# A change to a kernel

A Trainium2 kernel in Tile for eight cores. Each change is traced through the code before it is run; then its result is given, and at the end why.

## The inputs

From the reference program:

~~~python
kernel_name = 'mk_vit_tower_d1_tok_img1024_r4_2910c6'
~~~

The reference program's inputs, by name, type and shape, before any split over the cores:

~~~text
x: bfloat16 [32, 512, 256, 4]
L0_tok_weight: bfloat16 [256, 4]
L0_tok_weighted_sum: bfloat16 [256, 256]
L0_attn_Wq: bfloat16 [256, 256]
L0_attn_bq: bfloat16 [256]
L0_attn_Wk: bfloat16 [256, 256]
L0_attn_bk: bfloat16 [256]
L0_attn_Wv: bfloat16 [256, 256]
L0_attn_bv: bfloat16 [256]
L0_attn_Wo: bfloat16 [256, 256]
L0_attn_bo: bfloat16 [256]
L0_attn_Wpk: bfloat16 [256, 256]
L0_attn_bpk: bfloat16 [256]
L0_attn_Wpq: bfloat16 [256, 256]
L0_attn_bpq: bfloat16 [256]
L0_attn_rel_emb: bfloat16 [128, 256]
L0_attn_ln_g: bfloat16 [256]
L0_attn_ln_b: bfloat16 [256]
L0_ffn_router_w: bfloat16 [256, 8]
L0_ffn_router_b: bfloat16 [8]
L0_ffn_w1: bfloat16 [8, 256, 1024]
L0_ffn_b1: bfloat16 [8, 1024]
L0_ffn_w2: bfloat16 [8, 1024, 256]
L0_ffn_b2: bfloat16 [8, 256]
~~~

## The kernel

This version passes the check below. Parts that the changes do not touch are left out, as marked.

~~~python
import math
import numpy as np
import ml_dtypes
import concourse.bass as bass
from concourse.kernels.custom_comms import mesh
from concourse import mybir
F32 = mybir.dt.float32
BF = mybir.dt.bfloat16
U32 = mybir.dt.uint32
ALU = mybir.AluOpType
ACTF = mybir.ActivationFunctionType
AX = mybir.AxisListType
NPBF = ml_dtypes.bfloat16
GROUP = [list(range(8))]
def input_shard_spec():
    return {
        "x": (("core_a", "core_b", "hbm"), None, None, None),
        "L0_ffn_w1": (("core_a", "core_b", "hbm"), None, None),
        "L0_ffn_b1": (("core_a", "core_b", "hbm"), None),
        "L0_ffn_w2": (("core_a", "core_b", "hbm"), None, None),
        "L0_ffn_b2": (("core_a", "core_b", "hbm"), None),
    }
def _bucket(r):
    a = abs(r)
    if a <= 32:
        b = r
    else:
        b = (math.ceil(math.log(a / 32) / math.log(127 / 32) * 31 - 1e-5) + 32) * (1 if r > 0 else -1)
    return min(127, max(0, b + 64))
# ... lines 30 to 54 left out
def rstd(nc, t):
    nc.scalar.activation(out=t[:], in_=t[:], func=ACTF.Ln)
    nc.scalar.activation(out=t[:], in_=t[:], func=ACTF.Exp, scale=-0.5)
class K:
    pass
def load_consts(tc, k, pool, sp):
# ... lines 61 to 64 left out
    for group, where in (({"ident": ident}, pool), (early, sp), (cs, pool)):
        w = sum(v.shape[1] for v in group.values())
        t = where.tile([128, w], BF, name="c_" + next(iter(group)))
# ... lines 68 to 75 left out
    k.idf = pool.tile([128, 128], F32, name="c_idf")
    nc.gpsimd.tensor_copy(k.idf[:], k.ident)
def load_weights(tc, k, ins, pool):
    nc = tc.nc
    for n in ("Wq", "Wk", "Wv", "Wo", "Wpk", "Wpq"):
        t = pool.tile([128, 2, 256], BF, name="w_" + n)
        nc.gpsimd.dma_start(out=t[:], in_=ins["L0_attn_" + n][:, :].rearrange("(a p) f -> p a f", p=128))
        setattr(k, n, t)
def setup_tables(tc, k, ins, keep, sp):
    nc = tc.nc
    V = nc.vector
    if True:
        pp = k.pp
        rel = sp.tile([128, 256], BF, name="rel")
        nc.scalar.dma_start(out=rel[:], in_=ins["L0_attn_rel_emb"][:, :])
        bc = {}
        for n in ("ln_g", "ln_b", "bpk", "bpq"):
            t = sp.tile([128, 256], BF, name="bc_" + n)
            nc.scalar.dma_start(out=t[:], in_=ins["L0_attn_" + n][:].partition_broadcast(128))
            bc[n] = t
        st = sp.tile([128, 6], F32, name="st")
        mv = sp.tile([128, 2], F32, name="mv")
        V.bn_stats(out=st[:], in_=rel[:])
        V.bn_aggr(out=mv[:], in_=st[:])
        rs = sp.tile([128, 1], F32, name="rs")
        V.tensor_scalar(out=rs[:], in0=mv[:, 1:2], scalar1=1e-5, scalar2=None, op0=ALU.add)
        rstd(nc, rs)
        re0 = sp.tile([128, 256], F32, name="re0")
        V.tensor_scalar(out=re0[:], in0=rel[:], scalar1=mv[:, 0:1], scalar2=rs[:], op0=ALU.subtract, op1=ALU.mult)
        V.tensor_tensor(out=re0[:], in0=re0[:], in1=bc["ln_g"][:], op=ALU.mult)
        re = sp.tile([128, 256], BF, name="re")
        V.tensor_tensor(out=re[:], in0=re0[:], in1=bc["ln_b"][:], op=ALU.add)
        yield
        pt = pp.tile([128, 4, 256], BF, name="pt", tag="sm")
        for a in range(2):
            nc.tensor.transpose(pt[:, 0, a * 128:(a + 1) * 128], re[:, a * 128:(a + 1) * 128], k.ident)
        reT = sp.tile([128, 256], BF, name="reT")
        V.tensor_copy(reT[:], pt[:, 0, :])
        P = {}
        for n in ("pk", "pq"):
            yield
            ps = pp.tile([128, 256], F32, name="ps_" + n, tag="sm")
            W = k.Wpk if n == "pk" else k.Wpq
            for a in range(2):
                nc.tensor.matmul(ps[:], reT[:, a * 128:(a + 1) * 128], W[:, a, :], start=(a == 0), stop=(a == 1))
            t = sp.tile([128, 256], BF, name="t_" + n)
            V.tensor_tensor(out=t[:], in0=ps[:], in1=bc["b" + n][:], op=ALU.add)
            P[n] = t
        k.tabX = nc.dram_tensor("tabX", [256, 512], BF)
        k.tabY = nc.dram_tensor("tabY", [16, 32, 512], BF)
        zr = sp.tile([128, 16, 136], BF, name="zr")
# ... lines 127 to 130 left out
        k.pds = [[nc.dram_tensor(f"pd{i}_{t}", [4, 128, 512], BF) for t in range(4)] for i in range(3)]
        dpk = sp.tile([128, 2], F32, name="dpk")
        for n, g, dram in (("pk", k.gx, k.tabX), ("pq", k.gy, k.tabY)):
            for a in range(2):
                yield
                ps = pp.tile([128, 512], F32, name="ps_tab", tag="sm")
                nc.tensor.matmul(ps[:], P[n][:, a * 128:(a + 1) * 128], g[:], start=True, stop=True)
                t = sp.tile([128, 512], BF, name="t_tab", bufs=2)
# ... lines 139 to 145 left out
        cols = sp.tile([128, 2, 3, 8], BF, name="cols")
        yield
        ps2 = pp.tile([128, 2, 2], F32, name="ps2", tag="sm")
        for a in range(2):
            nc.tensor.matmul(ps2[:, a, :], P["pq"][:, a * 128:(a + 1) * 128], k.e2, start=True, stop=True)
        pq2 = sp.tile([128, 2, 2], F32, name="pq2")
# ... lines 152 to 156 left out
        k.WqE = keep.tile([128, 2, 16, 32], BF, name="WqE")
        k.WkE = keep.tile([128, 2, 16, 32], BF, name="WkE")
# ... lines 159 to 161 left out
        for W, E, lo, hi in ((k.Wq, k.WqE, 0, 1), (k.Wk, k.WkE, 1, 3)):
# ... lines 163 to 165 left out
            wT = sp.tile([128, 2, 256], BF, name="wT" + nm)
            yield
            pt = pp.tile([128, 4, 256], BF, name="pt", tag="sm")
# ... lines 169 to 173 left out
            pe = pp.tile([128, 2, 16, 3], F32, name="pe", tag="sm")
# ... lines 175 to 181 left out
        bcol = sp.tile([128, 2, 2], BF, name="bcol")
# ... lines 183 to 185 left out
        pd = pp.tile([1, 3, 16, 4], F32, name="pd", tag="sm")
# ... lines 187 to 195 left out
        brow = sp.tile([128, 16, 4, 32], F32, name="brow")
        nc.scalar.dma_start(out=brow[0:96:32].rearrange("v h r d -> v (h r d)"), in_=bc0[:, :])
        brb = sp.tile([1, 2, 256], BF, name="brb")
# ... lines 199 to 206 left out
        bd = nc.dram_tensor("bext_rows", [48, 128], F32)
        nc.sync.dma_start(out=bd[:, :].rearrange("(v a) b -> v (a b)", v=3), in_=brow[0:96:32].rearrange("v h r d -> v (h r d)"))
        k.bext = keep.tile([128, 48], F32, name="bext")
        brt = sp.tile([48, 128], F32, name="brt")
# ... lines 211 to 215 left out
        pb = pp.tile([128, 48], F32, name="pb", tag="sm")
        nc.tensor.transpose(pb[:], brt[:], k.idf[0:48, 0:48])
        V.tensor_copy(k.bext[:], pb[:])
        k.rowm = keep.tile([128, 2], F32, name="rowm")
# ... lines 220 to 222 left out
        k.ksc = keep.tile([128, 2], F32, name="ksc")
# ... lines 224 to 228 left out
        k.WoP = keep.tile([128, 8, 256], BF, name="WoP")
        for b in range(4):
            nc.sync.dma_start(out=k.WoP[32 * b:32 * b + 32, :, :], in_=ins["L0_attn_Wo"][:, :].rearrange("(i r) o -> r i o", r=32))
        bvb = sp.tile([128, 2, 2], BF, name="bvb")
# ... lines 233 to 235 left out
        po = pp.tile([128, 2], F32, name="po", tag="sm")
# ... lines 237 to 239 left out
        k.bo2 = keep.tile([128, 2], F32, name="bo2")
        V.tensor_tensor(out=k.bo2[:], in0=po[:], in1=bvb[:, 1, :], op=ALU.add)
# ... lines 242 to 244 left out
def put_values(nc, k, t, pv):
    src = pv[:].rearrange("p u (i o d) -> p u i o d", o=2, d=16)
    dst = k.Va[:, t:t + 2, :, :].rearrange("p u (i o) r -> p u i o r", o=2)
    for o in range(2):
        nc.scalar.copy(dst[:, :, :, o, 16 * o:16 * o + 16], src[:, :, :, o, :])
def tok_stage(tc, k, ins, sp, side):
    nc = tc.nc
    V = nc.vector
    T = nc.tensor
    pp = k.pp
    wd = sp.tile([128, 2, 4], F32, name="wd")
    V.tensor_copy(wd[:], k.wdb[:])
    wsT = sp.tile([128, 2, 256], BF, name="wsT")
# ... lines 258 to 260 left out
    def trans(c, n):
        if n == 0:
            xts[c] = sp.tile([128, 2, 4, 512], BF, name="xT", bufs=2)
        i, d = n // 4, n % 4
        if d % 2 == 0:
            pxs[c] = pp.tile([128, 1024], BF, name="px", bufs=2)
# ... lines 267 to 276 left out
    def mix(c, u):
        a, d = u // 4, u % 4
        cs = slice(c * 512, (c + 1) * 512)
        ph = pp.tile([128, 512], F32, name="ph", bufs=3)
        for i in range(2):
            T.matmul(ph[:], wsT[:, i, a * 128:(a + 1) * 128], xts[c][:, i, d, :], start=(i == 0), stop=(i == 1))
        if d == 0:
            nc.scalar.activation(out=k.hT[:, a, cs], in_=ph[:], func=ACTF.Copy, scale=wd[:, a, 0:1])
        else:
            V.scalar_tensor_tensor(out=k.hT[:, a, cs], in0=ph[:], scalar=wd[:, a, d:d + 1], in1=k.hT[:, a, cs], op0=ALU.mult, op1=ALU.add)
    def norm(c):
        cs = slice(c * 512, (c + 1) * 512)
        hb = sp.tile([128, 2, 512], BF, name="hb", bufs=2)
        sq = sp.tile([128, 2, 512], BF, name="sq", bufs=2)
        pm = pp.tile([128, 512], F32, name="pm")
        p2 = pp.tile([128, 512], F32, name="p2", tag="p2")
# ... lines 293 to 298 left out
        ms = sp.tile([128, 512], F32, name="ms", bufs=2)
        m2 = sp.tile([128, 512], F32, name="m2", bufs=2)
        nc.scalar.copy(ms[:], pm[:])
        nc.scalar.activation(out=m2[:], in_=pm[:], func=ACTF.Square)
        V.scalar_tensor_tensor(out=m2[:], in0=p2[:], scalar=1e-5, in1=m2[:], op0=ALU.add, op1=ALU.subtract)
        rstd(nc, m2)
        for a in range(2):
            xc = sp.tile([128, 512], F32, name="xc", bufs=2)
            nc.gpsimd.tensor_tensor(out=xc[:], in0=k.hT[:, a, cs], in1=ms[:], op=ALU.subtract)
            V.tensor_tensor(out=k.xh[:, a, cs], in0=xc[:], in1=m2[:], op=ALU.mult)
    def values(c, t):
        pv = pp.tile([128, 2, 256], F32, name="pv", tag="p2")
        for u in range(2):
            for a in range(2):
                o = c * 512 + (t + u) * 128
                T.matmul(pv[:, u, :], k.xh[:, a, o:o + 128], k.Wv[:, a, :], start=(a == 0), stop=(a == 1), skip_group_check=True)
        put_values(nc, k, c * 4 + t, pv)
    with tc.manual_schedule(engines={mybir.EngineType.PE}):
        pw = pp.tile([128, 1024], BF, name="px", bufs=2)
# ... lines 318 to 337 left out
def attention(tc, k, mode="plain", flag=None):
    nc = tc.nc
    V = nc.vector
    T = nc.tensor
# ... lines 342 to 344 left out
    with tc.sbuf_pool(name="atts", bufs=1) as sp, tc.psum_pool(name="attp", bufs=1) as pp:
        def project(W, h):
            p = pp.tile([128, 512], F32, name="prep")
            for a in range(2):
                for b in range(4):
                    T.matmul(p[32 * b:32 * b + 32, :], W[:, a, h, :], k.xh[:, a, b * 512:(b + 1) * 512], start=(a == 0), stop=(a == 1), skip_group_check=True)
            return p
        def prep_q(h, st):
            pq = project(k.WqE, h)
            st.qs = sp.tile([128, 512], BF, name="qs", bufs=4)
            nc.scalar.activation(out=st.qs[:], in_=pq[:], func=ACTF.Identity, bias=k.bext[:, h:h + 1])
            if mode == "shift":
                for b in range(4):
                    nc.sync.dma_start(out=st.qs[32 * b + 19:32 * b + 21, :], in_=k.mq[h, :, b, :])
            dram = qd[h]
            nc.sync.dma_start(out=dram[:, :, :].rearrange("r b t -> b r t"), in_=st.qs[:])
            k.later.append(lambda: spread_q(h, st))
        def spread_q(h, st):
            rep = sp.tile([128, 4, 512], BF, name="rep", bufs=2)
            a0 = qd[h][:, :, :]
            nc.sync.dma_start(out=rep[:].rearrange("p b t -> p (b t)"), in_=bass.AP(tensor=a0.tensor, offset=0, ap=[[0, 8], [2048, 16], [1, 2048]]))
            st.Qd = sp.tile([128, 4, 512], BF, name="dgq", bufs=3)
            m = k.rmask
            mb = bass.AP(tensor=m.tensor, offset=m.offset, ap=[list(m.ap[0]), [0, 64], [1, 8]])
            for b in range(4):
                eng = V if h == 0 and b > 0 else nc.gpsimd
                eng.tensor_tensor(out=st.Qd[:, b, :].rearrange("p (g r) -> p g r", r=8), in0=rep[:, b, :].rearrange("p (g r) -> p g r", r=8), in1=mb, op=ALU.mult)
        def prep_k(h, st):
            pk = project(k.WkE, h)
            st.KR = sp.tile([128, 512], BF, name="KR", bufs=4)
            st.KL = sp.tile([128, 256], BF, name="KL", bufs=4)
            V.tensor_scalar(out=st.KR[:], in0=pk[:], scalar1=k.ksc[:, 0:1], scalar2=k.bext[:, 16 + h:17 + h], op0=ALU.mult, op1=ALU.add)
            V.tensor_scalar(out=st.KL[:], in0=pk[:, 256:512], scalar1=k.ksc[:, 1:2], scalar2=k.bext[:, 32 + h:33 + h], op0=ALU.mult, op1=ALU.add)
            st.Y = sp.tile([128, 4, 4, 384], BF, name="Y", bufs=3)
        def tables(h):
            st = K()
            st.h = h
            st.TY = sp.tile([128, 377], BF, name="TY", bufs=3)
            a0 = k.tabY[:, :, :]
            nc.sync.dma_start(out=st.TY[:], in_=bass.AP(tensor=a0.tensor, offset=h * 32 * 512, ap=[[0, 4], [512, 32], [1, 377]]))
            st.WX = sp.tile([128, 504], BF, name="WX", bufs=3)
            a0 = k.tabX[:, :]
            nc.sync.dma_start(out=st.WX[:], in_=bass.AP(tensor=a0.tensor, offset=h * 16 * 512, ap=[[1, 8], [512, 16], [1, 504]]))
            return st
        def pfast(st, kt):
            st.ysb = sp.tile([128, 4, 377], BF, name="ysb", bufs=3)
            tiles = {}
            if kt % 2:
                py = pp.tile([128, 2, 512], F32, name="py")
                tiles = {0: py[:, 0, 0:377], 1: py[:, 1, 0:377]}
            for b in range(4):
                if b not in tiles:
                    tiles[b] = pp.tile([128, 4, 128], F32, name=f"ps{b}")[:].rearrange("p a b -> p (a b)")[:, 0:377]
# ... lines 398 to 406 left out
        def pstage(st, kt, bp):
            if bp == 0:
                st.ysb = sp.tile([128, 4, 377], BF, name="ysb", bufs=3)
            py = pp.tile([128, 2, 512], F32, name="py")
            for i in range(2):
                b = 2 * bp + i
                T.matmul(py[:, i, 0:377], st.KR[32 * b:32 * b + 32, kt * 128:(kt + 1) * 128], st.TY[32 * b:32 * b + 32, :], start=True, stop=True)
            V.tensor_copy(st.ysb[:, 2 * bp:2 * bp + 2, :], py[:, :, 0:377])
            if bp == 1:
                pstore(st, kt)
        def pstore(st, kt):
            if True:
                dram = k.pds[st.h % 3][kt]
                nc.sync.dma_start(out=dram[:, :, 0:377].rearrange("b k v -> k b v"), in_=st.ysb[:])
                flush()
                j0, j1 = (128 if kt == 0 else 0), (256 if kt == 3 else 384)
                a0 = dram[:, :, :]
                k.later.append(lambda: nc.sync.dma_start(out=st.Y[:, kt, :, j0:j1], in_=bass.AP(tensor=a0.tensor, offset=127 + j0, ap=[[511, 128], [65536, 4], [1, j1 - j0]])))
        def flush():
            todo, k.later = k.later, []
            for f in todo:
                f()
# ... lines 429 to 434 left out
        def qk(st, c, banks, late):
            for i in range(4):
                for b in range(4):
                    if ((b + c) % 4 == 0) != late:
                        continue
                    if i == 0:
                        banks[b] = pp.tile([128, 4, 128], F32, name=f"ps{b}")
                    kt, qt = groups[(b + c) % 4][2][i]
                    rows = slice(32 * b, 32 * b + 32)
                    lhsT = st.KL[rows, kt * 128 - 256:kt * 128 - 128] if qt < kt - 1 else st.KR[rows, kt * 128:(kt + 1) * 128]
                    T.matmul(banks[b][:, i, :], lhsT, st.qs[rows, qt * 128:(qt + 1) * 128], start=(i == 0), stop=True, skip_group_check=True)
        def bias(st, c, banks, mid):
            probs = [None] * 4
            kw = dict(start=False, stop=True, skip_group_check=True)
            for j in (1, 2, 0, 3):
# ... lines 450 to 467 left out
                pr = sp.tile([128, 4, 128], BF, name="pr", bufs=10)
# ... lines 469 to 471 left out
        def row_max(st):
            mc = sp.tile([128, 16], F32, name="mc", bufs=2)
            for b in range(4):
                mt = pp.tile([128, 4, 128], F32, name="cx")
# ... lines 476 to 478 left out
            mh = sp.tile([128, 2, 16], BF, name="mh", bufs=2)
# ... lines 480 to 482 left out
            mp = pp.tile([32, 128], BF, name="prep")
            T.transpose(mp[:], mh[:].rearrange("p i c -> p (i c)"), k.ident)
            mr = sp.tile([32, 128], BF, name="mr", bufs=2)
            V.tensor_copy(mr[:], mp[:])
            nc.sync.dma_start(out=k.mq[st.h, :, :, :].rearrange("i b (t q) -> (i b t) q", q=128), in_=mr[:])
        def ctx(st, c, probs):
            if mode == "max":
                if c == 3:
                    row_max(st)
                return
            if c == 0:
                st.cx = pp.tile([128, 512], F32, name="cx")
            for i in range(4):
                for b in range(4):
                    kt, qt = groups[(b + c) % 4][2][i]
                    T.matmul(st.cx[32 * b:32 * b + 32, qt * 128:(qt + 1) * 128], k.Va[:, b * 4 + kt, st.h, :], probs[b][:, i, :], start=(c == 0 and i == 0), stop=True, skip_group_check=True)
            if c == 3:
                cx = st.cx
                sh = sp.tile([128, 512], F32, name="sh", bufs=2)
                odd = st.h % 2
                V.stream_shuffle(out=sh[:], in_=cx[:], mask=shufs[odd])
                if mode == "plain":
                    k.later.append(lambda: nc.sync.dma_start(out=k.chk[:, st.h, :], in_=sh[0:128:32, :]))
                ls = sp.tile([128, 512], F32, name="ls", bufs=2)
                nc.scalar.activation(out=ls[:], in_=sh[:], func=ACTF.Ln)
                nc.scalar.activation(out=ls[:], in_=ls[:], func=ACTF.Exp, scale=-1.0)
                i = st.h // 2
                if odd:
                    cb = sp.tile([128, 512], BF, name="cb", bufs=2)
                    V.scalar_tensor_tensor(out=cb[:], in0=cx[:], scalar=k.rowm[:, 1:2], in1=ls[:], op0=ALU.mult, op1=ALU.mult)
                    eng = V if i == 7 else nc.gpsimd
                    eng.tensor_tensor(out=k.cn[:, i, :], in0=k.cn[:, i, :], in1=cb[:], op=ALU.add)
                else:
                    V.scalar_tensor_tensor(out=k.cn[:, i, :], in0=cx[:], scalar=k.rowm[:, 0:1], in1=ls[:], op0=ALU.mult, op1=ALU.mult)
        with tc.manual_schedule(engines={mybir.EngineType.PE, mybir.EngineType.SP}):
# ... lines 518 to 528 left out
            for t in (0, 2) if mode == "plain" else ():
                pv = pp.tile([128, 2, 256], F32, name="prep")
# ... lines 531 to 536 left out
            def pnext():
                if not todo:
                    flush()
                else:
                    h, kt, bp = todo.pop(0)
                    pstage(sts[h], kt, bp)
            prev = None
            for h in range(16):
                st = sts[h]
                if mode == "max":
                    st.mx = sp.tile([128, 4, 512], F32, name="mx", bufs=2)
                    nc.gpsimd.memset(st.mx[:], -3.0e38)
                for c in range(4):
                    banks = {}
                    qk(st, c, banks, False)
                    pnext()
                    def mid():
                        qk(st, c, banks, True)
                        pnext()
                    probs = bias(st, c, banks, mid)
                    if h == 0:
                        pnext()
# ... lines 559 to 561 left out
                    if h + 2 < 16:
# ... lines 563 to 565 left out
                        if c == 1:
                            prep_q(h + 2, sts[h + 2])
                    if mode == "plain" and c == 2 and 4 <= h < 12:
                        split(nc, k, (h - 4) // 4, (h - 4) % 4)
            ctx(*prev)
            flush()
            if mode != "max":
                return out_proj(tc, k, pp, flag and (lambda: flag(tc, k, pp, sp)))
def split(nc, k, a, b):
    cs = slice(b * 512, (b + 1) * 512)
    G = nc.gpsimd
    G.tensor_scalar(out=k.hT[:, a, cs], in0=k.hT[:, a, cs], scalar1=k.bo2[:, a:a + 1], scalar2=None, op0=ALU.add)
    G.tensor_copy(k.hi[:, a, cs], k.hT[:, a, cs])
    G.tensor_tensor(out=k.lo[:, a, cs], in0=k.hT[:, a, cs], in1=k.hi[:, a, cs], op=ALU.subtract)
def out_proj(tc, k, pp, flag):
    nc = tc.nc
    T = nc.tensor
    kw = dict(stop=True, skip_group_check=True)
    py = None
    pss = {}
    for jj in range(2):
        if jj:
            py = pp.tile([128, 2, 512], F32, name="py")
            pss[1] = [pp.tile([128, 512], F32, name="prep")[:], py[:, 0, :], py[:, 1, :], pp.tile([128, 512], F32, name="cx")[:]]
            pss[1] = [p.rearrange("p (u d) -> p u d", u=2) for p in pss[1]]
        else:
            pss[0] = [pp.tile([128, 4, 128], F32, name=f"ps{b}")[:].rearrange("p (u a) q -> p u (a q)", u=2) for b in range(4)]
    def residual(jj):
        for b in range(4):
            for u in range(2):
                o = 512 * b + 128 * (2 * jj + u)
                for a in range(2):
                    for i, x in enumerate((k.hi, k.lo)):
                        T.matmul(pss[jj][b][:, u, a * 128:(a + 1) * 128], x[:, a, o:o + 128], k.ident, start=(u == 0 and a == 0 and i == 0), **kw)
    def project(jj, pairs):
        for i in pairs:
            for u in range(2):
                o = 128 * (2 * jj + u)
                for b in range(4):
                    T.matmul(pss[jj][b][:, u, :], k.cn[32 * b:32 * b + 32, i, o:o + 128], k.WoP[32 * b:32 * b + 32, i, :], start=False, **kw)
    residual(0)
    project(0, range(8))
    residual(1)
    project(1, range(8))
    result = flag() if flag else None
    for b in range(4):
        nc.vector.tensor_copy(k.h32[:, 0:2, b, :], pss[0][b])
        nc.scalar.copy(k.ht[:, 0:2, b, :], pss[0][b])
    for b in range(4):
        if b < 2:
            nc.vector.tensor_copy(k.h32[:, 2:4, b, :], pss[1][b])
        else:
            nc.scalar.copy(k.h32[:, 2:4, b, :], pss[1][b])
    return result
def unsafe(tc, k, pp, sp):
    nc = tc.nc
    V = nc.vector
    junk = sp.tile([128, 256], BF, name="chkj")
    cnt = sp.tile([128, 2], BF, name="chkc")
    c = k.chk[:].rearrange("p h t -> p (h t)")
    with nc.allow_low_precision(reason="integers up to 256"):
        V.tensor_scalar(out=junk[:], in0=c, scalar1=2.0 ** -60, scalar2=0.0, op0=ALU.is_ge, op1=ALU.add, accum_out=cnt[:, 0:1])
        V.tensor_scalar(out=junk[:], in0=c, scalar1=2.0 ** 60, scalar2=0.0, op0=ALU.is_le, op1=ALU.add, accum_out=cnt[:, 1:2])
    pf = pp.tile([128, 512], F32, name="ps0")
    for i in range(2):
        nc.tensor.matmul(pf[:, 0:1], k.ones, cnt[:, i:i + 1], start=(i == 0), stop=(i == 1))
    flag = sp.tile([128, 1], U32, name="flag")
    V.tensor_scalar(out=flag[:], in0=pf[:, 0:1], scalar1=65535.5, scalar2=None, op0=ALU.is_ge)
    return nc.values_load(flag[0:1, 0:1], min_val=0, max_val=1)
def front(tc, ins, k, keep, tail=None):
    nc = tc.nc
    nc.scalar.preload_act_table_set("natural_log_exp_and_others")
    k.ht = keep.tile([128, 4, 4, 256], BF, name="ht")
    with tc.sbuf_pool(name="mid", bufs=1) as mid:
        k.hT = mid.tile([128, 2, 2048], F32, name="hT")
        k.h32 = k.hT[:].rearrange("p a (j b d) -> p (a j) b d", j=2, d=256)
        k.xh = mid.tile([128, 2, 2048], BF, name="xh")
        k.Va = mid.tile([128, 16, 16, 32], BF, name="Va")
        k.cn = mid.tile([128, 8, 512], BF, name="cn")
        k.hi = mid.tile([128, 2, 2048], BF, name="hi")
        k.lo = mid.tile([128, 2, 2048], BF, name="lo")
        k.tl = mid.tile([128, 4, 4, 256], BF, name="tl")
        k.bn = mid.tile([128, 16, 6], F32, name="bn")
        k.chk = mid.tile([128, 16, 16], F32, name="chk")
        k.qd = [nc.dram_tensor(f"qd{h}", [32, 4, 512], BF) for h in range(16)]
        k.mq = nc.dram_tensor("mq", [16, 2, 4, 512], BF)
        with tc.sbuf_pool(name="pres", bufs=1) as sp, tc.psum_pool(name="pre", bufs=1) as k.pp:
            consts = load_consts(tc, k, keep, sp)
            next(consts)
            k.wsr = sp.tile([128, 2, 256], BF, name="wsr")
            nc.scalar.dma_start(out=k.wsr[:], in_=ins["L0_tok_weighted_sum"][:, :].rearrange("(a p) i -> p a i", p=128))
            k.wdb = sp.tile([128, 2, 4], BF, name="wdb")
            nc.scalar.dma_start(out=k.wdb[:], in_=ins["L0_tok_weight"][:, :].rearrange("(a p) d -> p a d", p=128))
            k.xs = []
            for c in range(4):
                xt = sp.tile([128, 4, 256, 4], BF, name="xt", bufs=4)
                nc.sync.dma_start(out=xt[:], in_=ins["x"][c, :, :, :].rearrange("(t p) i d -> p t i d", p=128))
                k.xs.append(xt)
                if c == 0:
                    for _ in consts:
                        pass
            load_weights(tc, k, ins, keep)
            nc.gpsimd.memset(k.Va[:], 1.0)
            tok_stage(tc, k, ins, sp, setup_tables(tc, k, ins, mid, sp))
        load_ffn(tc, k, ins, keep)
        bad = attention(tc, k, flag=unsafe)
        with tc.If(bad):
            attention(tc, k, "max")
            attention(tc, k, "shift")
        tail()
def load_ffn(tc, k, ins, keep):
    nc = tc.nc
    k.w1 = keep.tile([128, 2, 1024], BF, name="w1")
    nc.gpsimd.dma_start(out=k.w1[:], in_=ins["L0_ffn_w1"][0, :, :].rearrange("(a p) f -> p a f", p=128))
    k.w2 = keep.tile([128, 8, 256], BF, name="w2")
    nc.gpsimd.dma_start(out=k.w2[:], in_=ins["L0_ffn_w2"][0, :, :].rearrange("(a p) f -> p a f", p=128))
    b1 = keep.tile([128, 8], BF, name="b1b")
    nc.gpsimd.dma_start(out=b1[:], in_=ins["L0_ffn_b1"][0, :].rearrange("(a p) -> p a", p=128))
    k.b1 = keep.tile([128, 8], F32, name="b1")
    nc.gpsimd.tensor_copy(k.b1[:], b1[:])
    k.b2 = keep.tile([128, 256], BF, name="b2")
    nc.gpsimd.dma_start(out=k.b2[:], in_=ins["L0_ffn_b2"][0, :].partition_broadcast(128))
    k.rwb = keep.tile([128, 2, 8], BF, name="rwb")
    nc.gpsimd.dma_start(out=k.rwb[:], in_=ins["L0_ffn_router_w"][:, :].rearrange("(a p) e -> p a e", p=128))
    k.rb = keep.tile([128, 8], BF, name="rb")
    nc.gpsimd.dma_start(out=k.rb[:], in_=ins["L0_ffn_router_b"][:].partition_broadcast(128))
def bc(ap, dims):
    return bass.AP(tensor=ap.tensor, offset=ap.offset, ap=[list(ap.ap[0])] + dims)
def parts3(nc, sp, src, n):
    g = [sp.tile([128, n], BF, name=f"g{i}") for i in range(3)]
    r1 = sp.tile([128, n], F32, name="r1")
    nc.gpsimd.tensor_copy(g[0][:], src)
    nc.gpsimd.tensor_tensor(out=r1[:], in0=src, in1=g[0][:], op=ALU.subtract)
    nc.gpsimd.tensor_copy(g[1][:], r1[:])
    nc.gpsimd.tensor_tensor(out=g[2][:], in0=r1[:], in1=g[1][:], op=ALU.subtract)
    return g
def slots_short(tc, k, sp, pp, v, ix, w, sl):
    nc = tc.nc
    V = nc.vector
    N = v.shape[1]
    T = 7
    thr = sp.tile([128, T], F32, name="sthr")
    lo = sp.tile([128, 1], F32, name="slo")
    base_t = sp.tile([128, T], F32, name="sbt")
    cmp = sp.tile([128, T, N], BF, name="scmp")
    cnt = sp.tile([128, T], F32, name="scnt")
    nj = sp.tile([128, T], F32, name="snj")
    ns = sp.tile([128, 1], F32, name="sns")
    V.memset(lo[:], 0.0)
    step = 0.125
    V.tensor_scalar(out=thr[:], in0=k.iota[:, 1:T + 1], scalar1=step, scalar2=None, op0=ALU.mult)
    g = parts3(nc, sp, v[:], N)
    cf = sp.tile([128, N], BF, name="cf")
    for it in range(7):
        V.tensor_tensor(out=cmp[:], in0=bc(v[:], [[0, T], [1, N]]), in1=bc(thr[:], [[1, T], [0, N]]), op=ALU.is_ge)
        if it < 6:
            V.tensor_scalar(out=base_t[:], in0=k.iota[:, 1:T + 1], scalar1=step / 8, scalar2=lo[:], op0=ALU.mult, op1=ALU.add)
        pc = pp.tile([128, T, N], F32, name="pcs", tag="sm")
        nc.tensor.matmul(pc[:], k.ones, cmp[:], start=True, stop=True)
        if it < 3:
            V.max_index(out=ix[:, 8 * it:8 * it + 8], in_max=v[:, 8 * it:8 * it + 8], in_values=w[it])
        V.tensor_reduce(out=cnt[:], in_=pc[:], axis=AX.X, op=ALU.add)
        V.tensor_scalar(out=nj[:], in0=cnt[:], scalar1=511.5, scalar2=0.0, op0=ALU.is_ge, op1=ALU.add, accum_out=ns[:])
        if it < 6:
            V.scalar_tensor_tensor(out=thr[:], in0=bc(ns[:], [[0, T]]), scalar=step, in1=base_t[:], op0=ALU.mult, op1=ALU.add)
        V.scalar_tensor_tensor(out=lo[:], in0=ns[:], scalar=step, in1=lo[:], op0=ALU.mult, op1=ALU.add)
        step /= 8
    m = sp.tile([128, N], F32, name="sm_")
    rc = sp.tile([128, 2], BF, name="src")
    with nc.allow_low_precision(reason="integers up to 24"):
        V.tensor_scalar(out=m[:], in0=v[:], scalar1=lo[:], scalar2=0.0, op0=ALU.is_ge, op1=ALU.add, accum_out=rc[:, 0:1])
    V.tensor_scalar(out=rc[:, 1:2], in0=m[:, N - 1:N], scalar1=1024.0, scalar2=None, op0=ALU.mult)
    pb = pp.tile([128, 2], F32, name="spb", tag="sm")
# ... lines 739 to 741 left out
    flag = sp.tile([128, 1], U32, name="sflag")
    pos = sp.tile([128, N], F32, name="spos")
    V.scalar_tensor_tensor(out=pos[:], in0=k.iota[:, 0:N], scalar=pb[:, 0:1], in1=m[:], op0=ALU.add, op1=ALU.mult)
    V.scalar_tensor_tensor(out=pos[:], in0=m[:], scalar=-1.0, in1=pos[:], op0=ALU.add, op1=ALU.add)
    bq = sp.tile([128, 3, N], F32, name="sbq")
    V.tensor_tensor(out=bq[:], in0=bc(pos[:], [[0, 3], [1, N]]), in1=bc(k.cut, [[1, 3], [0, N]]), op=ALU.is_ge)
    V.tensor_tensor(out=bq[:, 0, :], in0=bq[:, 0, :], in1=bq[:, 1, :], op=ALU.add)
    bqb = sp.tile([128, N], BF, name="sbqb")
    V.tensor_tensor(out=bqb[:], in0=bq[:, 0, :], in1=bq[:, 2, :], op=ALU.add)
    abb = sp.tile([128, N], BF, name="sabb")
    V.scalar_tensor_tensor(out=abb[:], in0=bqb[:], scalar=-128.0, in1=pos[:], op0=ALU.mult, op1=ALU.add)
    V.tensor_scalar(out=flag[:], in0=pb[:, 1:2], scalar1=512.0, scalar2=None, op0=ALU.not_equal)
    nc.gpsimd.tensor_copy(cf[:], ix[:])
    ohB = sp.tile([128, N, 4], BF, name="sohB")
    V.tensor_tensor(out=ohB[:], in0=bc(k.iota, [[0, N], [1, 4]]), in1=bc(bqb[:], [[1, N], [0, 4]]), op=ALU.is_equal)
    R = sp.tile([128, N, 5, 4], BF, name="sR")
    for i, x in enumerate((bc(cf[:], [[1, N], [0, 4]]), bc(k.part, [[0, N], [1, 4]]), bc(g[0][:], [[1, N], [0, 4]]), bc(g[1][:], [[1, N], [0, 4]]), bc(g[2][:], [[1, N], [0, 4]]))):
        nc.gpsimd.tensor_tensor(out=R[:, :, i, :], in0=ohB[:], in1=x, op=ALU.mult)
    pg = pp.tile([128, 20], F32, name="spg", tag="sm")
    for c in range(0, N, 8):
        oh = sp.tile([128, 8, 128], BF, name="soh", bufs=2)
        V.tensor_tensor(out=oh[:], in0=bc(k.iota, [[0, 8], [1, 128]]), in1=bc(abb[:, c:c + 8], [[1, 8], [0, 128]]), op=ALU.is_equal)
# ... lines 764 to 767 left out
def slots_long(tc, k, pp, s, sl):
    nc = tc.nc
    V = nc.vector
    with tc.sbuf_pool(name="longs", bufs=1) as sp:
        T = 7
        lo = sp.tile([128, 1], F32, name="lo")
        V.memset(lo[:], 0.0)
        thr = sp.tile([128, T], F32, name="thr")
        base_t = sp.tile([128, T], F32, name="base_t")
        cnt = sp.tile([128, T], BF, name="cnt")
        junk = sp.tile([128, T, 128], BF, name="junk", tag="ohA", bufs=2)
        ns = sp.tile([128, 1], F32, name="ns")
        nj = sp.tile([128, T], F32, name="nj")
        half = sp.tile([128, 128], BF, name="half")
        nc.gpsimd.memset(half[:], -0.5)
        off = sp.tile([128, T], BF, name="off")
# ... lines 784 to 786 left out
        V.tensor_scalar(out=thr[:], in0=k.iota[:, 1:T + 1], scalar1=step, scalar2=None, op0=ALU.mult)
        for it in range(10):
            if it >= 8:
                V.tensor_scalar(out=thr[:], in0=k.iota[:, 1:T + 1], scalar1=step, scalar2=lo[:], op0=ALU.mult, op1=ALU.add)
            with nc.allow_low_precision(reason="integers up to 128"):
                for j in range(4):
                    V.tensor_scalar(out=junk[:, j, :], in0=s, scalar1=thr[:, j:j + 1], scalar2=0.0, op0=ALU.is_ge, op1=ALU.add, accum_out=cnt[:, j:j + 1])
                for j in range(4, T):
                    nc.scalar.activation(out=junk[:, j, :], in_=s, func=ACTF.Sign, bias=thr[:, j:j + 1], scale=-1.0, accum_out=cnt[:, j:j + 1])
            if it < 7:
                V.tensor_scalar(out=base_t[:], in0=k.iota[:, 1:T + 1], scalar1=step / 8, scalar2=lo[:], op0=ALU.mult, op1=ALU.add)
            pc = pp.tile([128, T], F32, name="pc", tag="sm")
            nc.tensor.matmul(pc[:], k.ones, off[:], start=True, stop=True, skip_group_check=True)
            nc.tensor.matmul(pc[:, 0:4], k.ones, cnt[:, 0:4], start=False, stop=True, skip_group_check=True)
            nc.tensor.matmul(pc[:, 4:T], half[:], cnt[:, 4:T], start=False, stop=True, skip_group_check=True)
            V.tensor_scalar(out=nj[:], in0=pc[:], scalar1=511.5, scalar2=0.0, op0=ALU.is_ge, op1=ALU.add, accum_out=ns[:])
            if it < 7:
                V.scalar_tensor_tensor(out=thr[:], in0=bc(ns[:], [[0, T]]), scalar=step, in1=base_t[:], op0=ALU.mult, op1=ALU.add)
            V.scalar_tensor_tensor(out=lo[:], in0=ns[:], scalar=step, in1=lo[:], op0=ALU.mult, op1=ALU.add)
            step /= 8
        m = sp.tile([128, 128], F32, name="m")
        V.tensor_scalar(out=m[:], in0=s, scalar1=lo[:], scalar2=None, op0=ALU.is_ge)
        inc = sp.tile([128, 128], F32, name="inc")
        V.tensor_tensor_scan(out=inc[:], data0=k.ones, data1=m[:], initial=0.0, op0=ALU.mult, op1=ALU.add)
        rc = sp.tile([128, 1], BF, name="rc")
        V.tensor_copy(rc[:], inc[:, 127:128])
        pb = pp.tile([128, 1], F32, name="pbase", tag="sm")
        nc.tensor.matmul(pb[:], k.ltri, rc[:], start=True, stop=True)
        base = sp.tile([128, 1], F32, name="base")
        V.tensor_copy(base[:], pb[:])
        pos = sp.tile([128, 128], F32, name="pos")
        V.scalar_tensor_tensor(out=pos[:], in0=inc[:], scalar=base[:], in1=m[:], op0=ALU.add, op1=ALU.mult)
        V.tensor_scalar(out=pos[:], in0=pos[:], scalar1=-1.0, scalar2=None, op0=ALU.add)
        bq = sp.tile([128, 3, 128], F32, name="bq")
        for i in range(3):
            V.tensor_scalar(out=bq[:, i, :], in0=pos[:], scalar1=128.0 * (i + 1) - 0.5, scalar2=None, op0=ALU.is_ge)
        V.tensor_tensor(out=bq[:, 0, :], in0=bq[:, 0, :], in1=bq[:, 1, :], op=ALU.add)
        bqb = sp.tile([128, 128], BF, name="bqb")
        V.tensor_tensor(out=bqb[:], in0=bq[:, 0, :], in1=bq[:, 2, :], op=ALU.add)
        ab = sp.tile([128, 128], F32, name="ab")
        V.scalar_tensor_tensor(out=ab[:], in0=bqb[:], scalar=-128.0, in1=pos[:], op0=ALU.mult, op1=ALU.add)
        abb = sp.tile([128, 128], BF, name="abb")
        V.tensor_scalar(out=abb[:], in0=ab[:], scalar1=200.0, scalar2=None, op0=ALU.min)
        ohB = sp.tile([128, 128, 4], BF, name="ohB")
        V.tensor_tensor(out=ohB[:], in0=bc(k.iota, [[0, 128], [1, 4]]), in1=bc(bqb[:], [[1, 128], [0, 4]]), op=ALU.is_equal)
        g = parts3(nc, sp, s, 128)
        R = sp.tile([128, 128, 5, 4], BF, name="R")
        for i, v in enumerate((bc(k.iota, [[1, 128], [0, 4]]), bc(k.part, [[0, 128], [1, 4]]), bc(g[0][:], [[1, 128], [0, 4]]), bc(g[1][:], [[1, 128], [0, 4]]), bc(g[2][:], [[1, 128], [0, 4]]))):
            V.tensor_tensor(out=R[:, :, i, :], in0=ohB[:], in1=v, op=ALU.mult)
        pg = pp.tile([128, 5, 4], F32, name="pg", tag="sm")
        for c in range(0, 128, 8):
            ohA = sp.tile([128, 8, 128], BF, name="ohA", bufs=2)
# ... lines 839 to 842 left out
def post(tc, ins, outs, k):
    nc = tc.nc
    V = nc.vector
    out2 = outs[0][:, :, :].rearrange("b s d -> (b s) d")
    outv = out2.rearrange("(r b j p) d -> j p r b d", r=8, b=4, j=4)
    with tc.sbuf_pool(name="posts", bufs=1) as sp, tc.psum_pool(name="postp", bufs=1) as pp:
        pS = pp.tile([128, 8], F32, name="pS", tag="sm")
        for a in range(2):
            nc.tensor.matmul(pS[:], k.mean, k.rwb[:, a, :], start=(a == 0), stop=(a == 1))
        rwf = sp.tile([128, 2, 8], F32, name="rwf")
        rwc = sp.tile([128, 2, 16], BF, name="rwc")
# ... lines 854 to 856 left out
        V.tensor_tensor(out=rwc[:, :, 8:16], in0=rwf[:], in1=rwc[:, :, 0:8], op=ALU.subtract)
        pl = pp.tile([128, 16, 16], F32, name="pl")
        def gather(j):
            eh = sp.tile([128, 8, 4, 256], BF, name="eh", bufs=2)
            mesh.tile_mesh_allgather_device(tc, eh[:].rearrange("p r b d -> p r (b d)"), k.ht[:, j, :, :].rearrange("p b d -> p (b d)"), "R P F -> S P R F", replica_groups=GROUP)
            for r in range(8):
                nc.sync.dma_start(out=outv[j, :, r, :, :], in_=eh[:, r, :, :])
        def logits(j, bp):
            pt = pp.tile([128, 2, 4, 128], BF, name="pt", bufs=2)
            for i in range(2):
                for a in range(2):
                    for n, x in enumerate((k.ht, k.tl)):
                        nc.tensor.transpose(pt[:, i, 2 * n + a, :], x[:, j, 2 * bp + i, a * 128:(a + 1) * 128], k.ident)
            tT = sp.tile([128, 2, 4, 128], BF, name="tT", bufs=3)
            if bp == 0:
                nc.scalar.copy(tT[:], pt[:])
            else:
                V.tensor_copy(tT[:], pt[:])
            for i in range(2):
                t = 4 * (2 * bp + i) + j
                for a in range(2):
                    nc.tensor.matmul(pl[:, t, :], tT[:, i, a, :], rwc[:, a, :], start=(a == 0), stop=True, skip_group_check=True)
                    nc.tensor.matmul(pl[:, t, 0:8], tT[:, i, 2 + a, :], rwc[:, a, 0:8], start=False, stop=True, skip_group_check=True)
        gather(0)
        for j in (0, 1):
            for b in range(4):
                nc.gpsimd.tensor_tensor(out=k.tl[:, j, b, :], in0=k.h32[:, j, b, :], in1=k.ht[:, j, b, :], op=ALU.subtract)
        for b in range(4):
            nc.scalar.copy(k.ht[:, 2:4, b, :], k.h32[:, 2:4, b, :])
            V.tensor_tensor(out=k.tl[:, 2:4, b, :], in0=k.h32[:, 2:4, b, :], in1=k.ht[:, 2:4, b, :], op=ALU.subtract)
        for j in range(4):
            for b in range(4):
                V.bn_stats(out=k.bn[:, 4 * b + j, :], in_=k.h32[:, j, b, :])
        for j in range(4):
            for bp in range(2):
                logits(j, bp)
        lg = sp.tile([128, 16, 16], F32, name="lg")
        V.tensor_copy(lg[:], pl[:])
        mv = sp.tile([128, 16, 2], F32, name="mvh")
        for t in range(16):
            V.bn_aggr(out=mv[:, t, :], in_=k.bn[:, t, :])
        rs = sp.tile([128, 16], F32, name="rs2")
        V.tensor_scalar(out=rs[:], in0=mv[:, :, 1], scalar1=1e-5, scalar2=None, op0=ALU.add)
        rstd(nc, rs)
        z = sp.tile([128, 16, 8], F32, name="z")
        V.tensor_tensor(out=z[:], in0=lg[:, :, 0:8], in1=lg[:, :, 8:16], op=ALU.add)
        V.tensor_tensor(out=z[:], in0=z[:], in1=bc(rs[:], [[1, 16], [0, 8]]), op=ALU.mult)
        V.tensor_tensor(out=z[:], in0=z[:], in1=bc(k.rb[:], [[0, 16], [1, 8]]), op=ALU.add)
        mx = sp.tile([128, 16], F32, name="mx")
        V.tensor_reduce(out=mx[:], in_=z[:], axis=AX.X, op=ALU.max)
        V.tensor_tensor(out=z[:], in0=z[:], in1=bc(mx[:], [[1, 16], [0, 8]]), op=ALU.subtract)
        ez = sp.tile([128, 16, 8], F32, name="ez")
        nc.scalar.activation(out=ez[:], in_=z[:], func=ACTF.Exp)
        V.tensor_reduce(out=mx[:], in_=ez[:], axis=AX.X, op=ALU.add)
        V.reciprocal(out=mx[:], in_=mx[:])
        sc = sp.tile([128, 8, 16], F32, name="sc")
        V.tensor_tensor(out=sc[:].rearrange("p e t -> p t e"), in0=ez[:], in1=bc(mx[:], [[1, 16], [0, 8]]), op=ALU.mult)
        scx = sp.tile([128, 8, 16], F32, name="scx")
        mesh.tile_mesh_alltoall_device(tc, scx[:], sc[:], replica_groups=GROUP)
        for j in range(1, 4):
            gather(j)
        s = scx[:].rearrange("p r t -> p (r t)")
        N = 24
        v = sp.tile([128, N], F32, name="v")
        ix = sp.tile([128, N], U32, name="ix")
        w = [s] + [sp.tile([128, 128], F32, name=f"rest{i}")[:] for i in range(2)]
# ... lines 923 to 926 left out
        sl = sp.tile([128, 5, 4], F32, name="sl")
        bad = slots_short(tc, k, sp, pp, v, ix, w, sl)
        with tc.If(bad):
            slots_long(tc, k, pp, s, sl)
        idf = sp.tile([128, 4], F32, name="idf")
        V.scalar_tensor_tensor(out=idf[:], in0=sl[:, 0, :], scalar=128.0, in1=sl[:, 1, :], op0=ALU.mult, op1=ALU.add)
        pay = sp.tile([128, 1032], BF, name="pay")
        idu = pay[:, 1024:1032].bitcast(U32)
        V.tensor_copy(idu, idf[:])
        G = sp.tile([128, 4], F32, name="G")
        V.tensor_tensor(out=G[:], in0=sl[:, 3, :], in1=sl[:, 4, :], op=ALU.add)
        V.tensor_tensor(out=G[:], in0=G[:], in1=sl[:, 2, :], op=ALU.add)
        xT = sp.tile([128, 2, 512], BF, name="xT2")
        for j in range(4):
            xg = sp.tile([128, 256], BF, name="xg", bufs=4)
            nc.gpsimd.indirect_dma_start(out=xg[:], out_offset=None, in_=out2, in_offset=bass.IndirectOffsetOnAxis(ap=idu[:, j:j + 1], axis=0))
            st = sp.tile([128, 6], F32, name="st2", bufs=2)
            mv = sp.tile([128, 2], F32, name="mv2", bufs=2)
            V.bn_stats(out=st[:], in_=xg[:])
            V.bn_aggr(out=mv[:], in_=st[:])
            r = sp.tile([128, 1], F32, name="r2", bufs=2)
            V.tensor_scalar(out=r[:], in0=mv[:, 1:2], scalar1=1e-5, scalar2=None, op0=ALU.add)
            rstd(nc, r)
            xn = sp.tile([128, 256], BF, name="xn", bufs=2)
            V.tensor_scalar(out=xn[:], in0=xg[:], scalar1=mv[:, 0:1], scalar2=r[:], op0=ALU.subtract, op1=ALU.mult)
            px = pp.tile([128, 2, 128], BF, name="px", bufs=2)
# ... lines 953 to 955 left out
        h1 = sp.tile([128, 8, 512], BF, name="h1")
        for f in range(8):
            ph = pp.tile([128, 512], F32, name="ph", bufs=2)
            for a in range(2):
                nc.tensor.matmul(ph[:], k.w1[:, a, f * 128:(f + 1) * 128], xT[:, a, :], start=(a == 0), stop=(a == 1))
            if f % 2 == 0:
                nc.scalar.activation(out=h1[:, f, :], in_=ph[:], func=ACTF.Relu, bias=k.b1[:, f:f + 1])
            else:
                V.tensor_scalar(out=h1[:, f, :], in0=ph[:], scalar1=k.b1[:, f:f + 1], scalar2=0.0, op0=ALU.add, op1=ALU.max)
        for j in range(4):
            po = pp.tile([128, 256], F32, name="po", tag="pt", bufs=2)
            for f in range(8):
                nc.tensor.matmul(po[:], h1[:, f, j * 128:(j + 1) * 128], k.w2[:, f, :], start=(f == 0), stop=(f == 7))
            eo = sp.tile([128, 256], F32, name="eo", bufs=2)
            V.tensor_tensor(out=eo[:], in0=po[:], in1=k.b2[:], op=ALU.add)
            V.tensor_scalar(out=pay[:, j * 256:(j + 1) * 256], in0=eo[:], scalar1=G[:, j:j + 1], scalar2=None, op0=ALU.mult)
        every = sp.tile([128, 8, 1032], BF, name="every")
        mesh.tile_mesh_allgather_device(tc, every[:], pay[:], "R P F -> S P R F", replica_groups=GROUP)
        for e in range(8):
            ide = every[:, e, 1024:1032].bitcast(U32)
            group = []
            for j in range(4):
                d = nc.gpsimd.indirect_dma_start(out=out2, out_offset=bass.IndirectOffsetOnAxis(ap=ide[:, j:j + 1], axis=0), in_=every[:, e, j * 256:(j + 1) * 256], in_offset=None, compute_op=ALU.add)
                for g in group:
                    tc.declare_no_dep(d.ins, g.ins, reason="the tokens of one expert are distinct")
                group.append(d)
def kernel(tc, ins, outs):
    with tc.sbuf_pool(name="keep", bufs=1) as keep:
        k = K()
        front(tc, ins, k, keep, lambda: post(tc, ins, outs, k))
~~~

## The check

Each version is built for the chip and then run in the instruction-level simulator with its race detector on. The run must end, and the outputs must be finite and agree with the reference within bounds. A version can fail by a data race, a semaphore race, a deadlock, NaN or inf, wrong values, a read of memory that it has not written, or a refusal by the build. The simulator fills memory that was never written with NaN and refuses most reads of bytes that still belong to an earlier tile. Tile gives a tile its slot at its first write; tiles of one tag take their slots in the order in which the code first writes them, while other ready work may be reordered; a deadlock over slots is found when the kernel is built. The race detector takes semaphore waits and drains, with what follows from them, as order. Queue order serves between TensorE's matmuls and transposes, except in the row-tile case below; on another engine it does not order a compute instruction's write after an earlier compute instruction's read, whatever the distance. It also counts as data races, when nothing orders them, two engines on one PSUM bank and 32-partition quadrant, reads included; two matmuls from different row tiles of one tiling mode into one bank and quadrant; and two Pool instructions in which different Q7 cores both read or both write the same 16 partitions, the cores being counted from each operand's start partition. A wait on an engine's compute instruction covers its earlier compute instructions. Most reads of SBUF or PSUM bytes last written under another tensor's name are refused, padding included.

## Change 1, to the kernel above

~~~diff
--- before.py
+++ after.py
@@ -570,7 +570,7 @@
             ctx(*prev)
             flush()
             if mode != "max":
-                return out_proj(tc, k, pp, flag and (lambda: flag(tc, k, pp, sp)))
+                return out_proj(tc, k, pp, flag and (lambda py: flag(tc, k, py, sp)))
 def split(nc, k, a, b):
     cs = slice(b * 512, (b + 1) * 512)
     G = nc.gpsimd
@@ -581,11 +581,10 @@
     nc = tc.nc
     T = nc.tensor
     kw = dict(stop=True, skip_group_check=True)
-    py = None
+    py = pp.tile([128, 2, 512], F32, name="py")
     pss = {}
     for jj in range(2):
         if jj:
-            py = pp.tile([128, 2, 512], F32, name="py")
             pss[1] = [pp.tile([128, 512], F32, name="prep")[:], py[:, 0, :], py[:, 1, :], pp.tile([128, 512], F32, name="cx")[:]]
             pss[1] = [p.rearrange("p (u d) -> p u d", u=2) for p in pss[1]]
         else:
@@ -605,9 +604,9 @@
                     T.matmul(pss[jj][b][:, u, :], k.cn[32 * b:32 * b + 32, i, o:o + 128], k.WoP[32 * b:32 * b + 32, i, :], start=False, **kw)
     residual(0)
     project(0, range(8))
+    flagged = flag(py) if flag else None
     residual(1)
     project(1, range(8))
-    result = flag() if flag else None
     for b in range(4):
         nc.vector.tensor_copy(k.h32[:, 0:2, b, :], pss[0][b])
         nc.scalar.copy(k.ht[:, 0:2, b, :], pss[0][b])
@@ -616,8 +615,8 @@
             nc.vector.tensor_copy(k.h32[:, 2:4, b, :], pss[1][b])
         else:
             nc.scalar.copy(k.h32[:, 2:4, b, :], pss[1][b])
-    return result
-def unsafe(tc, k, pp, sp):
+    return nc.values_load(flagged[0:1, 0:1], min_val=0, max_val=1) if flag else None
+def unsafe(tc, k, py, sp):
     nc = tc.nc
     V = nc.vector
     junk = sp.tile([128, 256], BF, name="chkj")
@@ -626,12 +625,12 @@
     with nc.allow_low_precision(reason="integers up to 256"):
         V.tensor_scalar(out=junk[:], in0=c, scalar1=2.0 ** -60, scalar2=0.0, op0=ALU.is_ge, op1=ALU.add, accum_out=cnt[:, 0:1])
         V.tensor_scalar(out=junk[:], in0=c, scalar1=2.0 ** 60, scalar2=0.0, op0=ALU.is_le, op1=ALU.add, accum_out=cnt[:, 1:2])
-    pf = pp.tile([128, 512], F32, name="ps0")
+    pf = py[:, 1, 0:1]
     for i in range(2):
-        nc.tensor.matmul(pf[:, 0:1], k.ones, cnt[:, i:i + 1], start=(i == 0), stop=(i == 1))
+        nc.tensor.matmul(pf, k.ones, cnt[:, i:i + 1], start=(i == 0), stop=(i == 1))
     flag = sp.tile([128, 1], U32, name="flag")
-    V.tensor_scalar(out=flag[:], in0=pf[:, 0:1], scalar1=65535.5, scalar2=None, op0=ALU.is_ge)
-    return nc.values_load(flag[0:1, 0:1], min_val=0, max_val=1)
+    V.tensor_scalar(out=flag[:], in0=pf, scalar1=65535.5, scalar2=None, op0=ALU.is_lt)
+    return flag
 def front(tc, ins, k, keep, tail=None):
     nc = tc.nc
     nc.scalar.preload_act_table_set("natural_log_exp_and_others")
@@ -642,8 +641,8 @@
         k.xh = mid.tile([128, 2, 2048], BF, name="xh")
         k.Va = mid.tile([128, 16, 16, 32], BF, name="Va")
         k.cn = mid.tile([128, 8, 512], BF, name="cn")
-        k.hi = mid.tile([128, 2, 2048], BF, name="hi")
-        k.lo = mid.tile([128, 2, 2048], BF, name="lo")
+        k.hl = mid.tile([128, 2, 2, 2048], BF, name="hl")
+        k.hi, k.lo = k.hl[:, 0, :, :], k.hl[:, 1, :, :]
         k.tl = mid.tile([128, 4, 4, 256], BF, name="tl")
         k.bn = mid.tile([128, 16, 6], F32, name="bn")
         k.chk = mid.tile([128, 16, 16], F32, name="chk")
@@ -856,11 +855,15 @@
         V.tensor_copy(rwc[:, :, 0:8], rwf[:])
         V.tensor_tensor(out=rwc[:, :, 8:16], in0=rwf[:], in1=rwc[:, :, 0:8], op=ALU.subtract)
         pl = pp.tile([128, 16, 16], F32, name="pl")
-        def gather(j):
-            eh = sp.tile([128, 8, 4, 256], BF, name="eh", bufs=2)
-            mesh.tile_mesh_allgather_device(tc, eh[:].rearrange("p r b d -> p r (b d)"), k.ht[:, j, :, :].rearrange("p b d -> p (b d)"), "R P F -> S P R F", replica_groups=GROUP)
-            for r in range(8):
-                nc.sync.dma_start(out=outv[j, :, r, :, :], in_=eh[:, r, :, :])
+        bufs = [sp.tile([128, 8, 4, 256], BF, name=f"eh{i}")[:] for i in range(2)]
+        bufs.append(k.Va[:].rearrange("p a h r -> p (a h r)").rearrange("p (r b d) -> p r b d", r=8, b=4))
+        bufs.append(k.hl[:].rearrange("p i a t -> p (i a t)").rearrange("p (r b d) -> p r b d", r=8, b=4))
+        def gather(jj):
+            outs_ = [bufs[j].rearrange("p r b d -> p r (b d)") for j in jj]
+            with tc.collective(replica_groups=GROUP, shared_outs=outs_, sems=len(jj), stream="h") as cc:
+                incs = [cc.remote_dma_broadcast_einops(o, k.ht[:, j, :, :].rearrange("p b d -> p (b d)"), remote_sem=r, repeat="R P F -> S P R F") for j, o, r in zip(jj, outs_, cc.sems)]
+                for o, r, i in zip(outs_, cc.sems, incs):
+                    cc.wait_inc(r, i, acquire=[o])
         def logits(j, bp):
             pt = pp.tile([128, 2, 4, 128], BF, name="pt", bufs=2)
             for i in range(2):
@@ -877,12 +880,13 @@
                 for a in range(2):
                     nc.tensor.matmul(pl[:, t, :], tT[:, i, a, :], rwc[:, a, :], start=(a == 0), stop=True, skip_group_check=True)
                     nc.tensor.matmul(pl[:, t, 0:8], tT[:, i, 2 + a, :], rwc[:, a, 0:8], start=False, stop=True, skip_group_check=True)
-        gather(0)
+        for b in range(4):
+            nc.scalar.copy(k.ht[:, 2:4, b, :], k.h32[:, 2:4, b, :])
+        gather(range(4))
         for j in (0, 1):
             for b in range(4):
                 nc.gpsimd.tensor_tensor(out=k.tl[:, j, b, :], in0=k.h32[:, j, b, :], in1=k.ht[:, j, b, :], op=ALU.subtract)
         for b in range(4):
-            nc.scalar.copy(k.ht[:, 2:4, b, :], k.h32[:, 2:4, b, :])
             V.tensor_tensor(out=k.tl[:, 2:4, b, :], in0=k.h32[:, 2:4, b, :], in1=k.ht[:, 2:4, b, :], op=ALU.subtract)
         for j in range(4):
             for b in range(4):
@@ -912,9 +916,13 @@
         sc = sp.tile([128, 8, 16], F32, name="sc")
         V.tensor_tensor(out=sc[:].rearrange("p e t -> p t e"), in0=ez[:], in1=bc(mx[:], [[1, 16], [0, 8]]), op=ALU.mult)
         scx = sp.tile([128, 8, 16], F32, name="scx")
-        mesh.tile_mesh_alltoall_device(tc, scx[:], sc[:], replica_groups=GROUP)
-        for j in range(1, 4):
-            gather(j)
+        mesh.tile_mesh_alltoall_device(tc, scx[:], sc[:], replica_groups=GROUP, stream="s")
+        seen = nc.dram_tensor("seen", [128, 4], F32)
+        with tc.manual_schedule(engines={mybir.EngineType.SP}):
+            nc.sync.dma_start(out=seen[:, :], in_=scx[:, 0, 0:4])
+            for j in range(4):
+                for r in range(8):
+                    nc.sync.dma_start(out=outv[j, :, r, :, :], in_=bufs[j][:, r, :, :])
         s = scx[:].rearrange("p r t -> p (r t)")
         N = 24
         v = sp.tile([128, N], F32, name="v")
~~~

### Trace

1. The diff, in order.
 - `attention`: the flag lambda now takes `py`.
 - `out_proj`: the `py` tile (two PSUM banks) is named at the top; `flag(py)` moves between `project(0)` and `residual(1)`; `values_load` moves after the copies.
 - `unsafe`: its count goes to `py[:, 1, 0:1]` instead of a new `ps0` tile; `is_ge` becomes `is_lt`; it returns the tile.
 - `front`: `hi` and `lo` become views of one tile `hl`.
 - `post`: `gather` becomes one collective with four outputs (`eh0`, `eh1`, `Va`, `hl`) and four semaphores on stream "h". The `ht[:, 2:4]` copies move ahead of it. The alltoall is on stream "s". A DMA to `seen` and 32 stores go in an SP manual schedule.

2. Slot of `py`. The tag has one buffer. `py = pp.tile([128, 2, 512], ...)` is called early but gets its slot at its first write, now the flag matmul. Between call and write, `residual(0)` and `project(0)` write only `ps0` to `ps3`. Earlier `py` tiles are filled in `pstage`/`pfast` and read by copies that need nothing from `out_proj`. Could the tile be needed while an older one lives? No later accessor of an older one is printed, so the slot frees.

3. Bank contents of `py[:, 1]`. The flag matmuls run i=0 with start, i=1 with stop, into column 0. VectorE reads `pf` into `flag`. Then `pss[1][2]` is this same bank: `residual(1)`, b=2, u=0, a=0, i=0 writes columns 0 to 127 with start=True, which clears the bits of the whole bank and overwrites. A stale count cannot be added: the later columns find clear bits and overwrite, and column 0 is overwritten by the start matmul. The Trainium skill states this rule for a first matmul over its zero region. Can that write meet VectorE's read? Both are in one tile and overlap in column 0, so the tracked write-after-read dependency gives the wait.

4. Row tiles. The flag and residual matmuls use all 128 rows. `project(1)` uses row tile b with its own bank: b=0 `prep`, b=1 `py[:,0]`, b=2 `py[:,1]`, b=3 `cx`. Two row tiles never share a bank. The removed `ps0` tile takes away a wait on `pss[0][0]` copies, which only its own slot needed; the copies still depend on `project(0)`.

5. PE order. The call is inside the manual schedule for PE and SP. PE now waits in mid-stream for `cnt`, hence for `chk`, hence for 16 DMAs. Head 15's DMA is queued in `k.later` by the last `ctx(*prev)` and issued by the following `flush()`, before `out_proj`. It needs `sh`, from the last context matmuls, already earlier on PE. Does any of that need `residual(1)`? None does, so no cycle forms.

6. Polarity. `chk` is [128, 16, 16], 256 values per partition, so a safe run counts 128*256 = 32768 per test and 65536 in all. Formerly 65536 >= 65535.5 gave 1, and `tc.If(bad)` ran the max and shift passes on safe inputs. Now 65536 < 65535.5 is 0, and an unsafe run (a NaN fails both tests) gives 1. That agrees with `slots_short`, where `not_equal` 512 makes `bad`. So the plain result now reaches `post`.

7. Is the plain result sound, since the earlier run overwrote it? Plain and shift share `qk`, `bias`, `ctx` and `out_proj`; shift differs by rows 19:21 of `qs`, a per-query offset that normalisation by `ls` cancels. Plain sums within 2^±60 are finite. `Va` is completed in the plain pass, and `split` makes `hi`/`lo` for heads 4 to 11, c == 2: (h-4)//4 is 0 or 1 and (h-4)%4 is 0..3, all eight pieces. Parts of `bias` and the extension weights are left out and are not judged. `ht[:, 0:2]` and all of `h32` are written by the plain `out_proj`. No fault appears in the printed lines.

8. Shift mode passes `flag=None`: `flagged` is None and the final expression returns None. In plain mode `flag` lies in `atts`, and the return happens while that pool is open.

9. `hl`. Its shape [128, 2, 2, 2048] gives `hi` = [128, 2, 2048], indexed as `[:, a, cs]` and `[:, a, o:o+128]`; both slices are legal on a view. Bytes: 2*8192 per partition, the same as two tiles. `eh0` and `eh1` are 16 KiB each, as the two old `eh` buffers were, so space is unchanged.

10. Reused destinations. `Va` holds 16*16*32 = 8192 elements, `hl` 2*2*2048 = 8192, and the target 8*4*256 = 8192. `mid` stays open because `tail()` is called inside it. Could a peer write `Va` while this core's attention still reads it? `shared_outs` contains the view, so the ready signal takes dependencies on the tile's earlier accesses: the last `ctx` matmuls, and `hi`/`lo` matmuls in `out_proj`, including those in the `If`, which precede it as a unit. After `out_proj` nothing printed reads `Va` or `hl` as its old contents.

11. Sources. j=0,1 come from the ScalarE copies in `out_proj`; j=2,3 from `nc.scalar.copy(k.ht[:, 2:4, b, :], ...)`, now ahead of `gather(range(4))`. The `tl` subtractions still follow those copies. Nothing printed writes `ht` after the sends.

12. Waits. Four sends each take their own semaphore: `zip(jj, outs_, cc.sems)`, j=0 with the first, j=3 with the fourth. After all sends, `cc.wait_inc(r, i, acquire=[o])` waits each one's own increment. Could one transfer's increment satisfy another's wait? Separate semaphores exclude it. The alltoall has its own stream. The sends precede the `cc.wait_inc` calls on every core, so waiting for these increments cannot hold the eight cores in a ring; the internals of the collective call are not printed.

13. Stores. `seen` is [128, 4] F32 from `scx[:, 0, 0:4]`, same shape and dtype, with a tracked wait on the alltoall. SP then issues j=0 r=0, through j=1 r=7, to j=3 r=7: 32 stores to disjoint rows of `outv`. Each reads an acquired buffer. The later `indirect_dma_start` from `out2` depends on the same output tensor, so it waits for all stores by completion. The alltoall's inputs need none of the SP stores, so no cycle. The payload accumulates come after the gather of rows, likewise tracked.

14. Weighing. No certain fault was met. The riskiest access is the peers' write into `Va` and `hl`; listing them in `shared_outs` with an acquire per output closes it. The second is the count in `py[:, 1, 0:1]`, closed by the tile dependency and the start matmul. What remains is the unprinted collective interface and the plain path now deciding the output. The forecast is that the version passes.

Verdict before the run: it passes the check (chance of passing: 79 in 100).

### Result

The version passed the check.

## Why change 1 passed

A near version read memory that it had not written, or went out of bounds:

~~~text
concourse.bass_interp.WorkerFailure: Worker process crashed during simulation: 1 (exit code 1), 2 (exit code 1), 3 (exit code 1), 4 (exit code 1), 5 (exit code 1), 7 (exit code 1), 8 (exit code 1)
Worker 1 raised RuntimeError: Attempt to read data for sbuf tensor ht_98 (id: 6) accessed memory that's uninitialized
(The other workers' errors are in this exception's `raised`, and on stderr.)
~~~

From that version to this one:

~~~diff
--- before.py
+++ after.py
@@ -881,4 +881,6 @@
                     nc.tensor.matmul(pl[:, t, :], tT[:, i, a, :], rwc[:, a, :], start=(a == 0), stop=True, skip_group_check=True)
                     nc.tensor.matmul(pl[:, t, 0:8], tT[:, i, 2 + a, :], rwc[:, a, 0:8], start=False, stop=True, skip_group_check=True)
+        for b in range(4):
+            nc.scalar.copy(k.ht[:, 2:4, b, :], k.h32[:, 2:4, b, :])
         gather(range(4))
         for j in (0, 1):
@@ -886,5 +888,4 @@
                 nc.gpsimd.tensor_tensor(out=k.tl[:, j, b, :], in0=k.h32[:, j, b, :], in1=k.ht[:, j, b, :], op=ALU.subtract)
         for b in range(4):
-            nc.scalar.copy(k.ht[:, 2:4, b, :], k.h32[:, 2:4, b, :])
             V.tensor_tensor(out=k.tl[:, 2:4, b, :], in0=k.h32[:, 2:4, b, :], in1=k.ht[:, 2:4, b, :], op=ALU.subtract)
         for j in range(4):
~~~

The place most likely to break was the source of the four sends. `gather(range(4))` reads `k.ht[:, j, :, :]` for j = 0 to 3 at once. `out_proj` writes only `k.ht[:, 0:2, b, :]`; the halves for j = 2 and 3 come from `nc.scalar.copy(k.ht[:, 2:4, b, :], k.h32[:, 2:4, b, :])` in `post`.

In this version that loop stands before `gather(range(4))`, so each send is traced after its source's writer and Tile orders it behind the copy. The near version differs only in having those copies after the gather. Its message, a read of `ht_98` that is uninitialized, fits the sends for j = 2 and 3; the message names the tensor, not the instruction, but those sends are the only printed reads of `k.ht[:, 2:4]` traced ahead of its copies, and moving the copies alone made the version pass. The rule comes from the code and the message: dependencies follow the order in which accesses are traced, so a read traced before its writer gets no wait.

In the kernel before the change the copies followed `gather(0)`, which reads only j = 0, and `gather` for 1 to 3 came later. The returning data is safe because `acquire=[o]` makes this core's later reads of each buffer wait for its count; `wait_inc` itself holds no engine.

The trace in hindsight. The forecast was right. Step 11 decided it: the copies are "now ahead of `gather(range(4))`", an order the near version lacks, though step 14 ranked the peers' writes into `Va` and `hl` as riskiest instead.

Step 7 holds in the printed lines; its eight `split` pieces recount correctly.

Step 12 says "waits each one's own increment"; the call executes no wait, and later accesses of the acquired buffer wait. Its conclusion on separate semaphores stands.

Steps 10 and 12 rest partly on unprinted collective internals, step 7 on left-out parts of `bias`. The pass settles the doubts on the plain path and the ready signals for the simulator; the chip is not run.

To carry over. When single gathers are merged into one early collective, check for every slice sent that its writer is traced before the send, not merely somewhere in the same stage.
